# A change to a kernel

A Trainium2 kernel in raw Bass. Each change is traced through the code before it is run; then its result is given, and at the end why.

## The inputs

From the reference program:

~~~python
kernel_name = 'mk_conv_preact_d2_conv_nchw256_r4_c5e8cd'
~~~

The reference program's inputs, by name, type and shape:

~~~text
x: float32 [32, 64, 28, 28]
L0_conv_w1: float32 [256, 64, 3, 3]
L0_conv_bn1_scale: float32 [256]
L0_conv_bn1_bias: float32 [256]
L0_conv_bn1_mean: float32 [256]
L0_conv_bn1_var: float32 [256]
L0_conv_w2: float32 [256, 64, 3, 3]
L0_conv_bn2_scale: float32 [256]
L0_conv_bn2_bias: float32 [256]
L0_conv_bn2_mean: float32 [256]
L0_conv_bn2_var: float32 [256]
L0_conv_lambdas: float32 [4]
L1_conv_masks: float32 [8, 128, 128]
L1_conv_conv_w: float32 [1, 3, 7, 7]
L1_conv_in_gamma: float32 [64]
L1_conv_in_beta: float32 [64]
~~~

## The kernel

This version passes the check below. Parts that the changes do not touch are left out, as marked.

~~~python
from contextlib import ExitStack
import numpy as np
import concourse.bass as bass
from concourse import mybir
ALU = mybir.AluOpType
ACT = mybir.ActivationFunctionType
AX_X = mybir.AxisListType.X
F32 = mybir.dt.float32
BF16 = mybir.dt.bfloat16
F16 = mybir.dt.float16
P = 128
B, C, H, W = 32, 64, 28, 28
HW = H * W
HALF = HW // 2
RH = H // 2
NT = B // 2
# ... lines 17 to 20 left out
CH = 4
CP = CH * W
NJ = H // CH
MB, MH, MW = 8, 128, 128
KW = 7
NCH = 3
# ... lines 27 to 47 left out
LOW = 512 - HALF
AT_GROUP = 496
AT_ATT = 392
def wait(eng, sem, count):
    if count > 0:
        eng.wait_ge(sem, count)
def has(t):
    return 0 <= t < NT
def build(nc, x, w1, w2, par, scale1, masks, att_w, cst, sel, out):
    x_v = x.rearrange("(t i) c h w -> t (i c) (h w)", i=2)
    out_v = out.rearrange("(t i) c h w -> t (i c) (h w)", i=2)
    m_dram = nc.dram_tensor("mask_rows", (B, HW), F32, kind="Internal").ap()
# ... lines 60 to 62 left out
    with ctx:
        def sb(name, shape, dt):
            return ctx.enter_context(nc.sbuf_tensor(name, shape, dt))
# ... lines 66 to 76 left out
        RD = sb("RD", [P, 2, 2, 2, HW], F16)
        acc0 = sb("acc0", [P, 2, HW], F32)
# ... lines 79 to 85 stand in the diff
        dm = sb("dm", [P, 2, NT], F32)
        veps = sb("veps", [P, 2, NT], F32)
        nm1 = sb("nm1", [P, NT], F32)
        ve1 = sb("ve1", [P, NT], F32)
        r1 = sb("r1", [P, NT], F32)
        nmr1 = sb("nmr1", [P, NT], F32)
        dm2 = sb("dm2", [P, NT], F32)
        b1 = sb("b1", [P, NT], F32)
# ... lines 94 to 111 left out
        pv = sb("pv", [P, 4], F32)
        rs = sb("rs", [P, 4], F32)
# ... lines 114 to 126 left out
        kap = sb("kap", [P, 2], F32)
        kaps = sb("kaps", [P, 1], F32)
# ... lines 129 to 135 stand in the diff
        mhw = sb("mhw", [CP, MB + 2, NJ], F32)
        mlo = sb("mlo", [CP, MB, NJ], F32)
        mT = sb("mT", [CP, B, NJ], F32)
        mR = sb("mR", [CP, 2, CP], F32)
# ... lines 140 to 144 left out
        selz = late(11, W * CP, CH * KW).rearrange("p (w n) -> p w n", n=CP)
        scale_f = late(15, 2 * P)
        w1s = sb("w1s", [P, KS, 2 * P], F16)
        scale_s = sb("scale_s", [P, 2 * P], F16)
# ... lines 149 to 155 stand in the diff
        def inside(padded):
            at = padded[:, PW + 1:PW + 1 + (H - 1) * PW + W]
# ... lines 158 to 160 left out
        x_in = [sem(f"x_in{t}") for t in range(NT)]
        w1_in, w2_in, par_in, cst_in, mask_in, att_in = (
            sem(n) for n in ("w1_in", "w2_in", "par_in", "cst_in", "mask_in", "att_in"))
        cst_rest, scale_in, half_ones = sem("cst_rest"), sem("scale_in"), sem("half_ones")
        w1_signs, w1_ready, join_ready = sem("w1_signs"), sem("w1_ready"), sem("join_ready")
        w2_signs, w2_sums, w2_flips, w2_ready = (sem(n) for n in ("w2_signs", "w2_sums", "w2_flips", "w2_ready"))
        cleared, prep, prep_pow, bn1_ready = sem("cleared"), sem("prep"), sem("prep_pow"), sem("bn1_ready")
        parts_ready, mix_ready, beta_ready, beta_sum = (
            sem(n) for n in ("parts_ready", "mix_ready", "beta_ready", "beta_sum"))
        mask_h, mask_hs, mask_hw, mask_mix, mask_turned, mask_rows = (
            sem(n) for n in ("mask_h", "mask_hs", "mask_hw", "mask_mix", "mask_turned", "mask_rows"))
        mask_stored, band_made, band_ready, half_ready = (
            sem(n) for n in ("mask_stored", "band_made", "band_ready", "half_ready"))
# ... lines 174 to 178 left out
        var1, var2 = sem("var1"), sem("var2")
        rstd1, rstd2, shift2 = sem("rstd1"), sem("rstd2"), sem("shift2")
        bias1, shift1, square1 = sem("bias1"), sem("shift1"), sem("square1")
        signed, joined, packed = sem("signed"), sem("joined"), sem("packed")
        conv1_done, rounded1, whole1, parted1 = sem("conv1_done"), sem("rounded1"), sem("whole1"), sem("parted1")
        gated0, gated = sem("gated0"), sem("gated")
        conv2_done, rounded2, whole2, split = sem("conv2_done"), sem("rounded2"), sem("whole2"), sem("split")
        y_done, y_added, block_relu, x1_ready = (
            sem(n) for n in ("y_done", "y_added", "block_relu", "x1_ready"))
        mask_bc = [sem(f"mask_bc{i}") for i in range(2)]
        norm2, u_ready, turned, maxed, pooled, mask_col = (
            sem(n) for n in ("norm2", "u_ready", "turned", "maxed", "pooled", "mask_col"))
        att_done, sigm, att_stored = sem("att_done"), sem("sigm"), sem("att_stored")
        warm_ready, att_spread, picks_ready = sem("warm_ready"), sem("att_spread"), sem("picks_ready")
        att_bc = [sem(f"att_bc{i}") for i in range(2)]
        o_ready, o_last = sem("o_ready"), sem("o_last")
# ... lines 195 to 203 stand in the diff
        @block.sync
        def _(sp):
            def load_x(t):
                if has(t):
                    sp.dma_start(X[:, t, :], x_v[t]).then_inc(x_in[t], 16)
            def load_mask(t):
                if not has(t):
                    return
                wait(sp, u_ready, t - 1)
                for i in range(2):
                    sp.dma_start(mask_b[64 * i:64 * i + 64, t % 2, :],
                                 m_dram[t * 2 + i].partition_broadcast(64)).then_inc(mask_bc[t % 2], 16)
            def store_attention(t):
                if has(t) and t % 2:
                    sp.wait_ge(sigm, t // 2 + 1)
                    sp.dma_start(a_group[t // 2], att_s[:, :]).then_inc(att_stored, 16)
            def load_attention(t):
                if not has(t):
                    return
                sp.wait_ge(att_stored, (t // 2 + 1) * 16)
                wait(sp, o_ready, t - 1)
                for i in range(2):
                    sp.dma_start(att_b[64 * i:64 * i + 64, t % 2, :],
                                 a_dram[t * 2 + i].partition_broadcast(64)).then_inc(att_bc[t % 2], 16)
            def store_out(t):
                if not has(t):
                    return
                if t < POOL_SUMS:
                    sp.wait_ge(fin_added, t + 1)
                else:
                    sp.wait_ge(fin_last, t - POOL_SUMS + 1)
                sp.dma_start(out_v[t], o[:, t, :]).then_inc(stored, 16)
            load_x(0)
            for i in range(2):
                sp.dma_start(w1f[64 * i:64 * i + 64, :], w1).then_inc(w1_in, 16)
            load_x(1)
            sp.dma_start(mfull, masks.rearrange("b h w -> h b w")).then_inc(mask_in, 16)
            sp.dma_start(w2f, w2).then_inc(w2_in, 16)
# ... lines 242 to 248 stand in the diff
                sp.dma_start(m_dram.rearrange("(g b) (j n) -> g (b j) n", g=2, n=CP)[g], mR[:, g, :])\
                  .then_inc(mask_stored, 16)
# ... lines 251 to 264 stand in the diff
        def _(pool):
            def clear_borders():
                flat = S2[:, :, :, :].rearrange("p a q n -> p (a q) n")
                inside = flat[:, :, 2 * PW - 1:2 * PW + 1]
                sides = bass.AP(inside.tensor, inside.offset, [list(inside.ap[0]), list(inside.ap[1]),
                                                               [PW, H - 1], [1, 2]])
# ... lines 271 to 277 stand in the diff
                    for r in range(2):
                        for n in range(3):
                            pool.tensor_scalar(wa[:, i, r, n, :], cs[:, K_SEL:K_SEL + 64], part[:, n, r:r + 1],
                                               -GATE if i else 1.0, ALU.mult, ALU.mult).then_inc(mix_ready, 1)
            def power1(n):
# ... lines 283 to 288 stand in the diff
                pool.wait_ge(var2, t + 1)
                pool.tensor_tensor(r2[:, t:t + 1], ve2[:, t:t + 1], mhalf[:, 0:1], ALU.pow).then_inc(rstd2, 1)
                pool.wait_ge(rstd2, t + 1)
                pool.tensor_tensor(nmr2[:, t:t + 1], nm2[:, t:t + 1], r2[:, t:t + 1], ALU.mult).then_inc(shift2, 1)
            def make_u(t):
                if has(t):
                    pool.wait_ge(norm2, t + 1)
                    pool.wait_ge(mask_bc[t % 2], (t // 2 + 1) * 32)
                    pool.tensor_tensor(o[:, t, :], o[:, t, :], mask_b[:, t % 2, :], ALU.mult).then_inc(u_ready, 1)
# ... lines 298 to 305 stand in the diff
                    pool.wait_ge(u_ready, t + 1)
                    pool.wait_ge(att_bc[t % 2], (t // 2 + 1) * 32)
                    pool.tensor_tensor(o[:, t, :], o[:, t, :], att_b[:, t % 2, :], ALU.mult).then_inc(o_ready, 1)
            def add_x(t):
                if has(t):
                    pool.wait_ge(block_relu, t + 1)
                    pool.tensor_tensor(X[:, t, :], X[:, t, :], acc0[:, t % 2, :], ALU.add).then_inc(x1_ready, 1)
            def scale3(t):
# ... lines 314 to 317 left out
                pool.tensor_scalar(ve3[:, one], mv[:, 2, t, 1:2], EPS, None, ALU.add).then_inc(var3, 1)
                pool.wait_ge(var3, t + 1)
                pool.tensor_tensor(r3[:, one], ve3[:, one], mhalf[:, 0:1], ALU.pow).then_inc(rstd3, 1)
                pool.wait_ge(rstd3, t + 1)
                pool.tensor_tensor(nsc3[:, one], r3[:, one], ng5[:, :], ALU.mult).then_inc(nscale3, 1)
# ... lines 323 to 325 left out
                pool.tensor_scalar(sc3[:, one], nsc3[:, one], -1.0, None, ALU.mult).then_inc(scale3_ready, 1)
            def last_sum(t):
                if has(t):
                    pool.wait_ge(fin_relu, t + 1)
                    pool.tensor_tensor(o[:, t, :], o[:, t, :], X[:, t, :], ALU.add).then_inc(fin_added, 1)
            pool.memset(mhalf[:, :], -0.5).then_inc(half_ready, 1)
            pool.memset(E[:, :, :], 0.0).then_inc(cleared, 1)
# ... lines 333 to 367 stand in the diff
            scale3(15)
        @block.scalar
        def _(act):
            def sign_x(t):
                if not has(t):
                    return
                act.wait_ge(mean1, batch(t) + 1)
                wait(act, joined, t)
                act.activation(signs[:, :], X[:, t, :], ACT.Sign, bias=nm1[:, t:t + 1]).then_inc(signed, 1)
            def pack_signs(t):
                if not has(t):
                    return
                if t == 0:
                    act.wait_ge(cleared, 1)
                act.wait_ge(joined, t + 1)
                wait(act, conv1_done, t * 2 - 2)
                act.activation(inside(E[:, t % 2, :]), sums("join").rearrange("p (h w) -> p h w", w=W), ACT.Copy)\
                   .then_inc(packed, 1)
            def round_sums1(t, q):
                act.wait_ge(conv1_done, t * 2 + q + 1)
                wait(act, whole1, t * 2 + q)
# ... lines 389 to 391 left out
                wait(act, parted1, t * 2 + q - 1)
                wait(act, gated0, t * 2 + q - 1)
                act.activation(first[:, q, :], round1[:, :], ACT.Copy, bias=-ROUND).then_inc(whole1, 1)
            def round_sums2(t, hh):
                if not has(t):
                    return
                act.wait_ge(conv2_done, t * 2 + hh + 1)
                wait(act, whole2, t * 2 + hh - 1)
                wait(act, split, t * 2 + hh - 1)
                act.activation(round2[:, hh, :], sums(f"c2_{hh}"), ACT.Copy, bias=BASE - MID).then_inc(rounded2, 1)
            def move_back(t, hh):
                if not has(t):
                    return
                act.wait_ge(rounded2, t * 2 + hh + 1)
                wait(act, y_done, (t - 2) * 2 + hh + 1)
                act.activation(RD[:, t % 2, hh, 0, :], round2[:, hh, :], ACT.Copy, bias=-BASE).then_inc(whole2, 1)
            def relu_block(t):
                if has(t):
                    act.wait_ge(y_added, t + 1)
                    act.wait_ge(bias1, batch(t) + 1)
                    act.activation(acc0[:, t % 2, :], acc0[:, t % 2, :], ACT.Relu, bias=b1[:, t:t + 1])\
                       .then_inc(block_relu, 1)
            def normalise2(t):
                if has(t):
                    act.wait_ge(shift2, t + 1)
                    act.activation(o[:, t, :], X[:, t, :], ACT.Identity, bias=nmr2[:, t:t + 1],
                                   scale=r2[:, t:t + 1]).then_inc(norm2, 1)
            def sigmoid(t):
                if has(t) and t % 2:
                    act.wait_ge(att_done, t // 2 + 1)
# ... lines 422 to 427 stand in the diff
                if has(t):
                    act.wait_ge(scale3_ready, 2 * t + 2)
                    act.activation(o[:, t, :], o[:, t, :], ACT.Relu, bias=bi3[:, t:t + 1],
                                   scale=sc3[:, t:t + 1]).then_inc(fin_relu, 1)
            act.dma_start(prm[:, :], par).then_inc(par_in, 16)
# ... lines 433 to 439 stand in the diff
            act.activation(w1s[:, :, :].rearrange("p k o -> p (k o)"), w1f, ACT.Sign).then_inc(w1_signs, 1)
            act.wait_ge(scale_in, 16)
            act.activation(scale_s[:, :], scale_f, ACT.Sign).then_inc(w1_signs, 1)
            act.wait_ge(w2_in, 16)
            act.activation(w2s[:, :, :].rearrange("p s o -> p (s o)"), w2f, ACT.Sign).then_inc(w2_signs, 1)
            sign_x(1)
# ... lines 446 to 474 stand in the diff
            last_relu(14)
            last_relu(15)
        @block.vector
        def _(dve):
# ... lines 479 to 483 left out
            def stats_x(t):
                if has(t):
                    dve.wait_ge(x_in[t], 16)
                    stats_of(t, 0, X[:, t, :])
            def stats_x1(t):
                if has(t):
                    dve.wait_ge(x1_ready, t + 1)
                    stats_of(t, 1, X[:, t, :])
            def stats_o(t):
                if has(t):
                    if t < POOL_ATTENDS:
                        dve.wait_ge(o_ready, t + 1)
                    else:
                        dve.wait_ge(o_last, t - POOL_ATTENDS + 1)
                    stats_of(t, 2, o[:, t, :])
            def group_terms(n, a, z, nm, ve, mean, chain, count, var):
                ps = group_at(n, z - a).rearrange("p (t m) -> p m t", m=2)
                dve.tensor_scalar(nm[:, a:z], ps[:, 0, :], -1.0, None, ALU.mult).then_inc(mean, 1)
                dve.tensor_scalar(veps[:, n, a:z], ps[:, 1, :], EPS, None, ALU.add).then_inc(chain, 1)
                dve.tensor_tensor(dm[:, n, a:z], mv[:, n, a:z, 0], ps[:, 0, :], ALU.subtract).then_inc(chain, 1)
                dve.wait_ge(chain, 2 * count)
                if z - a == 1:
                    dve.scalar_tensor_tensor(ve[:, a:z], dm[:, n, a:z], dm[:, n, a:z], veps[:, n, a:z],
                                             ALU.mult, ALU.add).then_inc(var, 1)
                    return
                dve.tensor_tensor(dm2[:, a:z], dm[:, n, a:z], dm[:, n, a:z], ALU.mult).then_inc(square1, 1)
                dve.wait_ge(square1, count - 2)
                dve.tensor_tensor(ve[:, a:z], dm2[:, a:z], veps[:, n, a:z], ALU.add).then_inc(var, 1)
            def terms1(n):
                dve.wait_ge(group1, n + 1)
                group_terms(0, *BATCHES[n], nm1, ve1, mean1, steps1, n + 1, var1)
            def terms2(t):
# ... lines 516 to 529 stand in the diff
                   .then_inc(gated0, 1)
                dve.scalar_tensor_tensor(sums(f"c1_{q}"), first[:, q, :], -IMG, sums(f"c1_{q}"), ALU.mult, ALU.add)\
                   .then_inc(parted1, 1)
                dve.wait_ge(parted1, t * 2 + q + 1)
                wait(dve, conv2_done, t * 2 - 2)
                dve.scalar_tensor_tensor(inside(S2[:, t % 2, q, :]),
                                         sums(f"c1_{q}").rearrange("p (h w) -> p h w", w=W), thr[:, q:q + 1],
                                         gate0[:, q, :].rearrange("p (h w) -> p h w", w=W), ALU.is_gt, ALU.add)\
                   .then_inc(gated, 1)
            def split_sums(t, hh):
                if has(t):
                    dve.wait_ge(rounded2, t * 2 + hh + 1)
                    wait(dve, y_done, (t - 2) * 2 + hh + 1)
                    dve.scalar_tensor_tensor(RD[:, t % 2, hh, 1, :], round2[:, hh, :], BASE, sums(f"c2_{hh}"),
                                             ALU.subtract, ALU.subtract).then_inc(split, 1)
            def finish_block(t):
                if has(t):
                    dve.wait_ge(y_done, 2 * t + 2)
                    dve.wait_ge(rstd1, batch(t) + 1)
                    wait(dve, x1_ready, t - 1)
                    dve.scalar_tensor_tensor(acc0[:, t % 2, :], X[:, t, :], r1[:, t:t + 1], sums("y"),
                                             ALU.mult, ALU.add).then_inc(y_added, 1)
            def add_x(t):
# ... lines 553 to 566 stand in the diff
            def attend_last(t):
                dve.wait_ge(att_spread, t - POOL_ATTENDS + 1)
                dve.tensor_tensor(o[:, t, :], o[:, t, :], big[t % 2][:, LOW:LOW + HW], ALU.mult).then_inc(o_last, 1)
            def last_sum(t):
                dve.wait_ge(fin_relu, t + 1)
                dve.tensor_tensor(o[:, t, :], o[:, t, :], X[:, t, :], ALU.add).then_inc(fin_last, 1)
# ... lines 573 to 577 left out
            def scales():
                dve.wait_ge(prep_pow, 1)
# ... lines 580 to 595 left out
            def sign_weights():
                dve.wait_ge(w1_signs, 2)
                for s in range(KS):
                    dve.tensor_tensor(w1t[:, s, :], w1s[:, s, :], scale_s[:, :], ALU.mult).then_inc(w1_ready, 1)
            def flip_weights():
                dve.wait_ge(w2_sums, 1)
                dve.tensor_scalar(flip_row[:, :], small[0][:, 0:P], 0.0, 0.5, ALU.is_ge, ALU.subtract)\
                   .then_inc(w2_flips, 1)
                dve.wait_ge(w2_flips, 1)
                dve.scalar_tensor_tensor(w2t[:, :, :], w2s[:, :, :], 2.0 / GATE,
                                         flip_row[:, :].unsqueeze(1).to_broadcast([P, 9, P]),
                                         ALU.mult, ALU.mult).then_inc(w2_ready, 1)
# ... lines 608 to 629 left out
            def mask_work():
# ... lines 631 to 638 left out
                for r in range(n_r):
# ... lines 640 to 645 left out
                    dve.scalar_tensor_tensor(m_v[:, :, r, :], mhw[:, lo + 1:lo + 1 + MB, :], hi_w, mlo[:, :, :],
                                             ALU.mult, ALU.add).then_inc(mask_mix, 1)
                    dve.wait_ge(mask_mix, 2 * r + 2)
            def keep_mask_rows():
                dve.wait_ge(mask_turned, 1)
                for g in range(2):
                    dve.tensor_copy(mR[:, g, :], small[0][0:CP, CP * g:CP * (g + 1)]).then_inc(mask_rows, 1)
            def keep_band(i):
                dve.wait_ge(band_made, i + 1)
                n = NCH * 3 * CH
                dve.tensor_copy(band[:, :, RH * i:RH * (i + 1)],
                                small[i][0:CP, 0:RH * n].rearrange("p (w c) -> p c w", c=n)).then_inc(band_ready, 1)
            dve.memset(warm[:, :], 0.0).then_inc(warm_ready, 1)
# ... lines 659 to 663 left out
            dve.tensor_scalar(pv[:, :], prm[:, Q_VAR:Q_VAR + 4], EPS, None, ALU.add).then_inc(prep, 1)
            n_prep[0] += 1
            stats_x(0)
            terms1(0)
            dve.wait_ge(cst_in, 16)
            dve.tensor_copy(join_w[:, :], cs[:, K_JOIN:K_JOIN + P]).then_inc(join_ready, 1)
            stats_x(1)
            sign_weights()
            terms1(1)
# ... lines 673 to 724 stand in the diff
            stats_o(13)
            for t in range(POOL_ATTENDS, NT):
                attend_last(t)
                stats_o(t)
            for t in range(POOL_SUMS, NT):
                last_sum(t)
        @block.tensor
        def _(pe):
            def group_1(n):
# ... lines 734 to 755 stand in the diff
                mm.then_inc(joined, 1)
            def window(row0, dy, dx, src):
                at = (row0 + dy) * PW + dx
# ... lines 759 to 765 stand in the diff
                    for hh in range(2):
                        mm = pe.matmul(acc[:, LOW + HALF * hh:LOW + HALF * (hh + 1)],
                                       w1t[64 * hh:64 * hh + 64, s, q * P:(q + 1) * P],
                                       window(RH * hh, s // 3, s % 3, E[64 * hh:64 * hh + 64, t % 2, :]),
                                       start=(s == 0), stop=(s == KS - 1))
# ... lines 771 to 778 stand in the diff
                        for q in range(2):
                            mm = pe.matmul(acc[64 * q:64 * q + 64, LOW + HALF * r:LOW + HALF * (r + 1)],
                                           w2t[64 * r:64 * r + 64, s, 64 * q:64 * q + 64],
                                           window(RH * hh, s // 3, s % 3, S2[64 * r:64 * r + 64, t % 2, q, :]),
                                           start=(s == 0), stop=(s == 8))
                mm.then_inc(conv2_done, 1)
# ... lines 785 to 791 stand in the diff
                at = LOW + HALF * hh
                for m in range(6):
                    r, n = m // 3, m % 3
                    for i in range(2):
                        mm = pe.matmul(big[SLOT["y"]][64 * i:64 * i + 64, at:at + HALF], wa[:, i, r, n, :],
                                       RD[:, t % 2, hh, i, HALF * r:HALF * (r + 1)],
                                       start=(m == 0), stop=(m == 5))
                mm.then_inc(y_done, 1)
            def turn(t, n):
                if not has(t):
# ... lines 802 to 811 stand in the diff
                    at = (j - 3 * n) * (P + 2)
                    mm = pe.matmul(small[1 - n % 2][0:CP, at:at + P + 2], o[:, t, CP * j:CP * (j + 1)],
                                   cs[:, K_ID:K_ID + P + 2], start=True, stop=True)
                mm.then_inc(turned, 1)
            def attention(t):
                if not has(t) or t % 2 == 0:
                    return
                pe.wait_ge(pooled, t * 3 + 3)
                pe.wait_ge(mask_col, t + 1)
# ... lines 821 to 833 stand in the diff
                    pe.wait_ge(sigm, NT // 2)
                    pe.wait_ge(y_added, NT)
                for at in range(0, HW, CP):
                    row = at // CP * 4 + 2 * (t % 2)
                    for a, b in ((at, min(at + CP, HALF)), (max(at, HALF), at + CP)):
                        if a < b:
                            mm = pe.matmul(big[t % 2][:, LOW + a:LOW + b],
# ... lines 841 to 849 left out
            def resize_mask_w():
                pe.wait_ge(mask_hs, 1)
                pe.wait_ge(cst_rest, 16)
                pe.wait_ge(var1, 2)
# ... lines 854 to 857 left out
            def band_matrices(i):
                pe.wait_ge(att_in, 32)
                n = NCH * 3 * CH
                for w in range(RH):
                    mm = pe.matmul(small[i][0:CP, w * n:(w + 1) * n], selz[:, RH * i + w, :], atw[:, :],
                                   start=True, stop=True)
                mm.then_inc(band_made, 1)
            def turn_mask():
                pe.wait_ge(mask_mix, 8)
                for g in range(2):
                    mm = pe.matmul(small[0][0:CP, CP * g:CP * (g + 1)],
                                   mT[:, 16 * g:16 * g + 16, :].rearrange("p b j -> p (b j)"),
                                   cs[0:CP, K_ID:K_ID + CP], start=True, stop=True)
                mm.then_inc(mask_turned, 1)
# ... lines 872 to 883 left out
            def fold_beta():
                pe.wait_ge(beta_sum, 1)
                pe.wait_ge(cst_rest, 16)
# ... lines 887 to 955 stand in the diff
    f = np.float32
    inv = f(1.0) / f(n_out / n_in)
# ... lines 958 to 960 left out
    return (w / w.sum(axis=0, keepdims=True)).astype(f)
# ... lines 962 to 998 left out
        for dj in range(3):
# ... lines 1000 to 1015 left out
~~~

## The check

Each version is built for the chip and then run in the instruction-level simulator with its race detector on. The run must end, and the outputs must be finite and agree with the reference within bounds. A version can fail by a data race, a semaphore race, a deadlock, NaN or inf, wrong values, a read of memory that it has not written, or a refusal by the build. The simulator fills memory that was never written with NaN and refuses most reads of bytes that still belong to an earlier tile.

## Change 1, to the kernel above

~~~diff
--- before.py
+++ after.py
@@ -79,7 +79,7 @@
         mask_b = sb("mask_b", [P, 2, HW], F32)
         att_b = sb("att_b", [P, 2, HW], F32)
         picks = sb("picks", [4 * NJ, 4 * NJ, 64], F32)
-        red = sb("red", [CP, NCH, NJ + 2, 4], F32)
+        red = sb("red", [CP, 2, NCH, NJ + 2, 4], F32)
         att_s = sb("att_s", [4 * NJ, CP], F32)
         bnst = sb("bnst", [P, 3, NT, 2, 6], F32)
         mv = sb("mv", [P, 3, NT, 2], F32)
@@ -129,7 +129,7 @@
         beta = sb("beta", [P, 1], F32)
         g5 = sb("g5", [P, 2], F32)
         ng5 = sb("ng5", [P, 1], F32)
-        mhalf = sb("mhalf", [P, 4], F32)
+        mhalf = sb("mhalf", [P, 8], F32)
         warm = sb("warm", [P, HALF], F16)
         idle = sb("idle", [P, 4], F32)
         mh = sb("mh", [MW, MB, H], F32)
@@ -149,7 +149,7 @@
         w2s = sb("w2s", [P, 9, 2 * 64], F16)
         big = [ctx.enter_context(nc.psum_tensor(f"big{i}", [P, BIG], F32)) for i in range(3)]
         small = [ctx.enter_context(nc.psum_tensor(f"small{i}", [P, 512], F32)) for i in range(2)]
-        SLOT = {"c1_0": 0, "join": 0, "c1_1": 1, "c2_0": 1, "y": 2, "c2_1": 2}
+        SLOT = {"c2_0": 0, "c1_1": 0, "c1_0": 1, "y": 1, "c2_1": 2, "join": 2}
         def sums(name, first_half=0, halves=2):
             at = LOW + HALF * first_half
             return big[SLOT[name]][:, at:at + halves * HALF]
@@ -195,9 +195,12 @@
         var3, rstd3, nscale3, scale3_ready = sem("var3"), sem("rstd3"), sem("nscale3"), sem("scale3_ready")
         fin_relu, fin_added, fin_last = sem("fin_relu"), sem("fin_added"), sem("fin_last")
         stored = sem("stored")
-        BATCHES = [(0, 1), (1, 2), (2, 4), (4, 8), (8, 12), (12, 16)]
+        BATCHES = [(0, 1), (1, 2), (2, 6), (6, 10), (10, 16)]
+        BATCH_STEP = {2: 3, 6: 4}
+        X_STATS = {0: (6, 7), 1: (8, 9), 2: (10, 11), 3: (12, 13), 4: (14,), 5: (15,)}
         def batch(t):
             return next(n for n, (a, z) in enumerate(BATCHES) if a <= t < z)
+        POOL_MASKS = NT - 1
         POOL_ATTENDS = NT - 2
         POOL_SUMS = NT - 3
         block = ctx.enter_context(nc.Block())
@@ -242,7 +245,7 @@
             sp.dma_start(cs[:, K_FIRST:K_N], cst[:, K_FIRST:K_N]).then_inc(cst_rest, 16)
             sp.dma_start(selz, sel).then_inc(att_in, 16)
             sp.dma_start(atw[:, :], att_w).then_inc(att_in, 16)
-            for t in range(2, 7):
+            for t in range(2, NT):
                 load_x(t)
             for g in range(2):
                 sp.wait_ge(mask_rows, g + 1)
@@ -251,14 +254,16 @@
             sp.wait_ge(mask_stored, 32)
             load_mask(0)
             for k in range(1, NT):
-                load_x(k + 6)
                 load_mask(k)
-                store_out(k - 5)
-                store_attention(k - 2)
-                if k % 2:
+                store_attention(k - 3)
+                if k % 2 == 0:
+                    load_attention(k - 4)
                     load_attention(k - 3)
-                    load_attention(k - 2)
-            for t in range(NT - 5, NT):
+                store_out(k - 7)
+            store_attention(13)
+            load_attention(12)
+            load_attention(13)
+            for t in range(NT - 7, NT):
                 store_out(t)
             sp.wait_ge(stored, NT * 16)
         @block.gpsimd
@@ -271,7 +276,7 @@
                 pool.memset(flat[:, :, 0:PW + 1], 0.0).then_inc(cleared, 1)
                 pool.memset(flat[:, :, PAD - PW - 1:PAD], 0.0).then_inc(cleared, 1)
                 pool.memset(sides, 0.0).then_inc(cleared, 1)
-                pool.memset(red[:, :, :, :], 0.0).then_inc(cleared, 1)
+                pool.memset(red[:, :, :, :, :], 0.0).then_inc(cleared, 1)
             def mix_weights():
                 pool.wait_ge(parts_ready, 1)
                 for i in range(2):
@@ -283,6 +288,13 @@
                 a, z = BATCHES[n]
                 pool.wait_ge(var1, n + 1)
                 pool.tensor_tensor(r1[:, a:z], ve1[:, a:z], mhalf[:, 0:z - a], ALU.pow).then_inc(rstd1, 1)
+            def make_bias1(n):
+                a, z = BATCHES[n]
+                pool.wait_ge(beta_ready, 1)
+                pool.wait_ge(rstd1, n + 1)
+                pool.tensor_tensor(nmr1[:, a:z], nm1[:, a:z], r1[:, a:z], ALU.mult).then_inc(shift1, 1)
+                pool.wait_ge(shift1, n + 1)
+                pool.tensor_scalar(b1[:, a:z], nmr1[:, a:z], beta[:, :], None, ALU.add).then_inc(bias1, 1)
             def power2(t):
                 if not has(t):
                     return
@@ -298,8 +310,8 @@
             def mask_column(t):
                 if not has(t):
                     return
-                wait(pool, att_done, t // 2)
-                pool.tensor_copy(red[:, 2, 1:NJ + 1, 2 * (t % 2):2 * (t % 2) + 2].rearrange("p j b -> p b j"),
+                wait(pool, att_done, t // 2 - 1)
+                pool.tensor_copy(red[:, t // 2 % 2, 2, 1:NJ + 1, 2 * (t % 2):2 * (t % 2) + 2].rearrange("p j b -> p b j"),
                                  mT[:, 2 * t:2 * t + 2, :]).then_inc(mask_col, 1)
             def attend(t):
                 if has(t):
@@ -333,35 +345,38 @@
             pool.wait_ge(half_ready, 1)
             power1(0)
             pool.wait_ge(prep, 1)
-            pool.tensor_tensor(rs[:, :], pv[:, :], mhalf[:, :], ALU.pow).then_inc(prep_pow, 1)
+            pool.tensor_tensor(rs[:, :], pv[:, :], mhalf[:, 0:4], ALU.pow).then_inc(prep_pow, 1)
             clear_borders()
             power1(1)
             pool.wait_ge(cst_rest, 16)
             mix_weights()
+            power1(2)
+            for n in range(3):
+                make_bias1(n)
             pool.wait_ge(cleared, CLEARED)
             pool.wait_ge(mask_mix, 8)
             for k in range(1, NT):
-                if k % 4 == 3 or k == 1:
-                    if has(k + 1):
-                        power1(batch(k + 1))
-                power2(k - 2)
-                mask_column(k - 2)
-                make_u(k - 2)
-                scale3(k - 5)
+                attend(k - 5)
                 add_x(k - 1)
-                attend(k - 4)
-                last_sum(k - 5)
-            power2(14)
-            mask_column(14)
-            make_u(14)
-            scale3(11)
-            attend(12)
-            last_sum(11)
+                last_sum(k - 7)
+                scale3(k - 6)
+                if k in BATCH_STEP:
+                    power1(BATCH_STEP[k])
+                    make_bias1(BATCH_STEP[k])
+                power2(k - 1)
+                mask_column(k - 1)
+                make_u(k - 1)
+            attend(11)
+            scale3(10)
+            last_sum(9)
             power2(15)
             mask_column(15)
-            make_u(15)
+            attend(12)
+            scale3(11)
+            last_sum(10)
+            attend(13)
             scale3(12)
-            attend(13)
+            last_sum(11)
             scale3(13)
             last_sum(12)
             scale3(14)
@@ -422,6 +437,7 @@
                     wait(act, att_stored, t // 2 * 16)
                     act.activation(att_s[:, :], small[0][0:4 * NJ, AT_ATT:AT_ATT + CP], ACT.Sigmoid).then_inc(sigm, 1)
             def repeat_picks():
+                act.wait_ge(cst_rest, 16)
                 act.activation(picks[:, :, :], cs[0:4 * NJ, K_ID:K_ID + 4 * NJ].unsqueeze(2)
                                .to_broadcast([4 * NJ, 4 * NJ, 64]), ACT.Copy).then_inc(picks_ready, 1)
             def last_relu(t):
@@ -433,7 +449,7 @@
             act.dma_start(cs[:, 0:K_FIRST], cst[:, 0:K_FIRST]).then_inc(cst_in, 16)
             act.dma_start(scale_f, scale1.partition_broadcast(P)).then_inc(scale_in, 16)
             act.wait_ge(half_ready, 1)
-            act.activation(idle[:, :], mhalf[:, :], ACT.Sign)
+            act.activation(idle[:, :], mhalf[:, 0:4], ACT.Sign)
             sign_x(0)
             pack_signs(0)
             act.wait_ge(w1_in, 32)
@@ -446,29 +462,26 @@
             for q in range(2):
                 round_sums1(0, q)
             pack_signs(1)
-            round_sums2(0, 0)
-            move_back(0, 0)
-            for k in range(1, NT):
-                round_sums2(k - 1, 1)
-                move_back(k - 1, 1)
-                sign_x(k + 1)
-                round_sums1(k, 0)
-                normalise2(k - 2)
-                round_sums1(k, 1)
-                relu_block(k - 1)
-                pack_signs(k + 1)
-                last_relu(k - 5)
+            for k in range(NT):
                 round_sums2(k, 0)
                 move_back(k, 0)
-                sigmoid(k - 2)
-            round_sums2(15, 1)
-            move_back(15, 1)
-            normalise2(14)
-            relu_block(15)
-            last_relu(11)
-            act.wait_ge(cst_rest, 16)
+                if has(k + 1):
+                    round_sums1(k + 1, 0)
+                round_sums2(k, 1)
+                move_back(k, 1)
+                sigmoid(k - 3)
+                if has(k + 1):
+                    round_sums1(k + 1, 1)
+                sign_x(k + 2)
+                normalise2(k - 1)
+                pack_signs(k + 2)
+                last_relu(k - 6)
+                relu_block(k)
+            sigmoid(13)
+            last_relu(10)
             repeat_picks()
             normalise2(15)
+            last_relu(11)
             last_relu(12)
             sigmoid(15)
             last_relu(13)
@@ -516,14 +529,6 @@
                 if has(t):
                     dve.wait_ge(group2, t + 1)
                     group_terms(1, t, t + 1, nm2, ve2, mean2, steps2, t + 1, var2)
-            def make_bias1(n):
-                a, z = BATCHES[n]
-                if n == 0:
-                    dve.wait_ge(beta_ready, 1)
-                dve.wait_ge(rstd1, n + 1)
-                dve.tensor_tensor(nmr1[:, a:z], nm1[:, a:z], r1[:, a:z], ALU.mult).then_inc(shift1, 1)
-                dve.wait_ge(shift1, n + 1)
-                dve.tensor_scalar(b1[:, a:z], nmr1[:, a:z], beta[:, :], None, ALU.add).then_inc(bias1, 1)
             def gates(t, q):
                 dve.wait_ge(whole1, t * 2 + q + 1)
                 dve.tensor_scalar(gate0[:, q, :], first[:, q, :], thr[:, q:q + 1], GATE, ALU.is_gt, ALU.mult)\
@@ -553,14 +558,19 @@
                 dve.wait_ge(block_relu, t + 1)
                 dve.wait_ge(x1_ready, t)
                 dve.tensor_tensor(X[:, t, :], X[:, t, :], acc0[:, t % 2, :], ALU.add).then_inc(x1_ready, 1)
+            def make_u(t):
+                dve.wait_ge(norm2, t + 1)
+                dve.wait_ge(mask_bc[t % 2], (t // 2 + 1) * 32)
+                dve.wait_ge(u_ready, t)
+                dve.tensor_tensor(o[:, t, :], o[:, t, :], mask_b[:, t % 2, :], ALU.mult).then_inc(u_ready, 1)
             def reduce_chunks(t, n):
                 if not has(t):
                     return
                 dve.wait_ge(turned, t * 3 + n + 1)
-                wait(dve, att_done, t // 2)
+                wait(dve, att_done, t // 2 - 1)
                 j0, nj = 3 * n, min(3, NJ - 3 * n)
                 ps = small[1 - n % 2][0:CP, 0:nj * (P + 2)].rearrange("p (j m) -> p j m", m=P + 2)
-                dst = [red[:, c, 1 + j0:1 + j0 + nj, 2 * (t % 2):2 * (t % 2) + 2] for c in range(2)]
+                dst = [red[:, t // 2 % 2, c, 1 + j0:1 + j0 + nj, 2 * (t % 2):2 * (t % 2) + 2] for c in range(2)]
                 dve.tensor_reduce(dst[1], ps[:, :, 0:P].rearrange("p j (i c) -> p j i c", i=2), AX_X, ALU.max)\
                    .then_inc(maxed, 1)
                 dve.tensor_copy(dst[0], ps[:, :, P:P + 2]).then_inc(pooled, 1)
@@ -673,52 +683,49 @@
             keep_mask_h()
             scales()
             thresholds()
+            stats_x(2)
             dve.wait_ge(cleared, CLEARED)
-            for q in range(2):
-                gates(0, q)
-                if q == 0:
-                    flip_weights()
-                    mask_work()
+            gates(0, 0)
+            flip_weights()
+            mask_work()
+            gates(0, 1)
             mix_scales()
+            for t in range(3, 6):
+                stats_x(t)
             keep_beta()
-            make_bias1(0)
-            make_bias1(1)
-            stats_x(2)
-            stats_x(3)
-            split_sums(0, 0)
-            keep_band(0)
-            for k in range(1, NT):
-                if k in (1, 3, 7, 11):
-                    terms1(batch(k + 1))
-                split_sums(k - 1, 1)
-                terms2(k - 2)
-                stats_o(k - 5)
-                gates(k, 0)
-                finish_block(k - 1)
-                if k == 1:
+            terms1(2)
+            for k in range(NT):
+                stats_o(k - 6)
+                split_sums(k, 0)
+                if k in BATCH_STEP:
+                    terms1(BATCH_STEP[k])
+                stats_x1(k - 1)
+                reduce_chunks(k - 2, 0)
+                if has(k + 1):
+                    gates(k + 1, 0)
+                if k == 0:
+                    keep_band(0)
+                    keep_band(1)
+                split_sums(k, 1)
+                terms2(k - 1)
+                if k == 0:
                     keep_mask_rows()
-                    keep_band(1)
-                gates(k, 1)
-                for n in range(3):
-                    reduce_chunks(k - 2, n)
-                if k in (1, 3, 7, 11):
-                    make_bias1(batch(k + 1))
-                if k < 3:
-                    stats_x(2 * k + 2)
-                    stats_x(2 * k + 3)
-                else:
-                    stats_x(k + 5)
-                split_sums(k, 0)
-                stats_x1(k - 1)
-            split_sums(15, 1)
-            terms2(14)
-            stats_o(11)
-            finish_block(15)
-            for n in range(3):
-                reduce_chunks(14, n)
+                if has(k + 1):
+                    gates(k + 1, 1)
+                finish_block(k)
+                reduce_chunks(k - 2, 1)
+                reduce_chunks(k - 2, 2)
+                for t in X_STATS.get(k, ()):
+                    stats_x(t)
+            stats_o(10)
             add_x(15)
             stats_x1(15)
+            reduce_chunks(14, 0)
             terms2(15)
+            stats_o(11)
+            reduce_chunks(14, 1)
+            reduce_chunks(14, 2)
+            make_u(15)
             stats_o(12)
             for n in range(3):
                 reduce_chunks(15, n)
@@ -734,22 +741,23 @@
                 a, z = BATCHES[n]
                 pe.wait_ge(local[0], z)
                 wait(pe, var1, n)
-                wait(pe, pooled, 3 * (a - 3))
+                if n >= 3:
+                    wait(pe, pooled, 3 * (a - 6))
                 pe.matmul(group_at(0, z - a), cs[:, K_PAIR:K_PAIR + P],
                           mv[:, 0, a:z, :].rearrange("p t m -> p (t m)"), start=True, stop=True).then_inc(group1, 1)
             def group_2(t):
                 if not has(t):
                     return
                 pe.wait_ge(local[1], t + 1)
-                wait(pe, pooled, 3 * t - 1)
-                wait(pe, sigm, t // 2)
+                wait(pe, pooled, 3 * t - 4)
+                wait(pe, sigm, (t - 1) // 2)
                 pe.matmul(group_at(1), cs[:, K_PAIR:K_PAIR + P], mv[:, 1, t, :], start=True, stop=True)\
                   .then_inc(group2, 1)
             def join(t):
                 if not has(t):
                     return
                 pe.wait_ge(signed, t + 1)
-                wait(pe, gated, 2 * t - 1)
+                wait(pe, split if t > 1 else packed, 2 * t - 2 if t > 1 else t)
                 for hh in range(2):
                     mm = pe.matmul(sums("join", hh, 1), join_w[:, :], signs[:, HALF * hh:HALF * (hh + 1)],
                                    start=True, stop=True)
@@ -759,7 +767,9 @@
                 return bass.AP(src.tensor, src.offset + at, [list(src.ap[0]), [PW, RH], [1, W]])
             def conv1(t, q):
                 pe.wait_ge(packed, t + 1)
-                if q == 1:
+                if q == 0:
+                    wait(pe, y_added, t - 1)
+                else:
                     wait(pe, split, 2 * t - 1)
                 acc = big[SLOT[f"c1_{q}"]]
                 for s in range(KS):
@@ -771,8 +781,8 @@
                 mm.then_inc(conv1_done, 1)
             def conv2(t, hh):
                 pe.wait_ge(gated, 2 * t + 2)
-                if hh == 1:
-                    wait(pe, y_added, t)
+                if hh == 1 and has(t + 1):
+                    pe.wait_ge(packed, t + 2)
                 acc = big[SLOT[f"c2_{hh}"]]
                 for s in range(9):
                     for r in range(2):
@@ -785,7 +795,9 @@
             def mix(t, hh):
                 if not has(t):
                     return
-                pe.wait_ge(split, 2 * t + 2)
+                pe.wait_ge(split, 2 * t + hh + 1)
+                if has(t + 1):
+                    pe.wait_ge(gated, 2 * t + 3)
                 pe.wait_ge(whole2, 2 * t + hh + 1)
                 if t == 0 and hh == 0:
                     pe.wait_ge(mix_ready, 12)
@@ -802,10 +814,11 @@
                     return
                 if n == 0:
                     pe.wait_ge(u_ready, t + 1)
-                    pe.wait_ge(var1, batch(min(t + 3, NT - 1)) + 1)
+                    wait(pe, var1, sum(k <= t + 2 for k in BATCH_STEP) + 3)
                     wait(pe, pooled, t * 3)
                 elif n == 1:
-                    pe.wait_ge(var2, t + 1)
+                    wait(pe, var2, t + 1 if t == 14 else min(t + 2, NT))
+                    wait(pe, sigm, t // 2)
                 else:
                     pe.wait_ge(pooled, t * 3 + 1)
                 for j in range(3 * n, min(3 * n + 3, NJ)):
@@ -821,13 +834,13 @@
                 for m in range(9):
                     c, dj = m // 3, m % 3
                     mm = pe.matmul(small[0][0:4 * NJ, AT_ATT:AT_ATT + CP],
-                                   red[:, c, dj:dj + NJ, :].rearrange("p j b -> p (j b)"),
+                                   red[:, t // 2 % 2, c, dj:dj + NJ, :].rearrange("p j b -> p (j b)"),
                                    band[:, m * CH:(m + 1) * CH, :].rearrange("p k w -> p (k w)"),
                                    start=(m == 0), stop=(m == 8))
                 mm.then_inc(att_done, 1)
-            def keep_clock(n):
+            def keep_clock(n, slot):
                 for _ in range(n):
-                    pe.matmul(big[2][:, LOW:512], warm[:, 0:P], warm[:, :], start=True, stop=True)
+                    pe.matmul(big[slot][:, LOW:512], warm[:, 0:P], warm[:, :], start=True, stop=True)
             def spread_attention(t):
                 if t == POOL_ATTENDS:
                     pe.wait_ge(picks_ready, 1)
@@ -887,69 +900,66 @@
                 pe.matmul(small[1][:, 0:1], cs[:, K_FOLD:K_FOLD + P], kaps[:, :],
                           start=True, stop=True).then_inc(beta_sum, 1)
             pe.wait_ge(warm_ready, 1)
-            keep_clock(16)
+            keep_clock(16, 0)
             pe.wait_ge(cst_in, 16)
             group_1(0)
-            keep_clock(5)
+            keep_clock(5, 0)
             pe.wait_ge(join_ready, 1)
             join(0)
             group_1(1)
             resize_mask()
-            keep_clock(6)
+            keep_clock(6, 0)
             pe.wait_ge(w1_ready, KS)
             conv1(0, 0)
             sum_weights(False)
             conv1(0, 1)
             resize_mask_w()
+            join(1)
             sum_weights(True)
-            join(1)
             pe.wait_ge(w2_ready, 1)
-            conv2(0, 0)
-            fold_beta()
-            pe.wait_ge(w2_flips, 1)
-            band_matrices(0)
-            conv2(0, 1)
-            pe.wait_ge(beta_ready, 1)
-            group_1(2)
-            for k in range(1, NT):
-                conv1(k, 0)
-                if k == 2:
-                    pe.wait_ge(mask_rows, 2)
-                group_2(k - 2)
-                conv1(k, 1)
-                if k == 1:
-                    pe.wait_ge(band_ready, 1)
-                    turn_mask()
+            for k in range(NT):
+                conv2(k, 0)
+                if k == 0:
+                    fold_beta()
+                    pe.wait_ge(beta_ready, 1)
+                    group_1(2)
+                if k in BATCH_STEP:
+                    group_1(BATCH_STEP[k])
+                if has(k + 1):
+                    conv1(k + 1, 0)
+                if k == 0:
+                    pe.wait_ge(w2_flips, 1)
+                    band_matrices(0)
                     pe.wait_ge(var1, 3)
                     band_matrices(1)
-                mix(k - 1, 0)
-                mix(k - 1, 1)
-                join(k + 1)
-                if k == 2:
+                attention(k - 3)
+                turn(k - 2, 0)
+                conv2(k, 1)
+                if k == 1:
+                    pe.wait_ge(mask_rows, 2)
+                group_2(k - 1)
+                if has(k + 1):
+                    conv1(k + 1, 1)
+                if k == 0:
                     pe.wait_ge(band_ready, 2)
-                for n in range(3):
-                    turn(k - 2, n)
-                conv2(k, 0)
-                conv2(k, 1)
-                attention(k - 2)
-                if k == 1:
-                    pe.wait_ge(band_ready, 2)
-                if k in (2, 6, 10):
-                    group_1(batch(k + 2))
-            group_2(14)
-            mix(15, 0)
-            mix(15, 1)
+                    turn_mask()
+                for hh in range(2):
+                    mix(k, hh)
+                turn(k - 2, 1)
+                turn(k - 2, 2)
+                join(k + 2)
+            attention(13)
             for n in range(3):
                 turn(14, n)
-            pe.wait_ge(y_added, NT)
-            keep_clock(8)
+            pe.wait_ge(split, 2 * NT)
+            keep_clock(8, 2)
             group_2(15)
-            keep_clock(10)
+            keep_clock(10, 2)
             for n in range(3):
                 turn(15, n)
-            keep_clock(3)
+            keep_clock(3, 2)
             attention(15)
-            keep_clock(2)
+            keep_clock(2, 2)
             for t in range(POOL_ATTENDS, NT):
                 spread_attention(t)
 def resize_weights(n_in, n_out):
~~~

### Trace

Step 1. Hunks in order.
- `red` gains a pair dimension of 2; `mhalf` widens to 8.
- `SLOT`: big[0] holds c2_0 and c1_1, big[1] holds c1_0 and y, big[2] holds c2_1 and join.
- `BATCHES` becomes five groups, with `BATCH_STEP`, `X_STATS`, `POOL_MASKS`.
- SP: all x loads go up front; attention and output stores move by iterations.
- Pool: 5-D memset of `red`, `make_bias1` moved from DVE, `mask_column` waits one pair less, loop reordered.
- ACT: loop reordered; the `cst_rest` wait moves into `repeat_picks`.
- DVE: `make_u(15)` new, `red` indexed by `t // 2 % 2`, loop reordered.
- PE: waits of group_1, group_2, join, conv1, conv2, mix, turn change; `keep_clock` takes a slot; loop reordered.

Step 2. big[0]. `conv1(t,1)` waits `split, 2 * t - 1`. For t=1 that is 1, so split_sums(0,0) has read c2_0(0), and that split itself follows `rounded2`, so ACT has read it too. `conv2(t,0)` waits gated 2t+2, hence c1_1(t) is used up. Both hand-overs are covered for t=8 (split 15, gated 18) and t=15 (29, 32).

Step 3. big[1]. `conv1(t,0)` waits `y_added, t - 1`: conv1(8,0) runs in k=7 and needs y(6) read, count 7. `mix(t,·)` waits gated 2t+3, which is gates(t+1,0). Is y(14) protected at mix(15,0), where no conv1(16,0) exists and `has(t + 1)` drops the gated wait? group_2(14), earlier on PE, waits `local[1]` 15; stats_x1(14) needs x1_ready 15, which needs block_relu 15, which needs y_added 15. That chain protects it.

Step 4. big[2]. `join(k+2)` waits split 2t-2 = 2k+2, so c2_1(k) is consumed; join(1) waits packed 1. `conv2(t,1)` waits packed t+2, so join(t+1) is read. For conv2(15,1) the wait is skipped: the last contents are c2_1(14), and mix(14,1) waited split 30. The final `keep_clock(8, 2)` follows `split, 2 * NT`. The early `keep_clock(…, 0)` writes are followed only by PE writes in big[0].

Step 5. small[0]: PE order in trip k is attention(k-3), group_2(k-1), turn(k-2,1). `group_at` is left out; the waits fit group 0 in small[1] and group 1 in small[0]. At k=4, group_2(3) waits pooled 5 (reduce(1,1)) and sigm 1 (attention(1)). turn(2,1) waits var2 4, covering group_2(3), and sigm 1. At k=2, what orders group_2(1) after the reads of group_2(0)? turn(0,0) waited u_ready 1, which follows norm2, shift2 and var2 1. At k=1, `mask_rows` 2 guards turn_mask's data.

Step 6. The tail looks suspicious: turn(14,1) writes small[0], then group_2(15) waits only pooled 41, while reduce(14,1) is 44. Can PE write during that read? DVE order is `reduce_chunks(14, 0)`, `terms2(15)`, `stats_o(11)`, `reduce_chunks(14, 1)`, and terms2(15) waits group2 16. So the reduce starts only after the group matmul completed. The PSUM page says `first_mm` clears bits and not data, so turn(14,1)'s columns survive. turn(14,2) needs pooled 43, from reduce(14,0), which precedes terms2(15): no cycle. turn(15,0) waits pooled 45 and turn(15,1) waits var2 16.

Step 7. small[1]. group_1(2) follows `beta_ready` 1 and needs local[0] 6; stats_x(2) to stats_x(5) precede `keep_beta`. band_matrices(1) follows var1 3. group_1(3) at k=2 needs local[0] 10: k=0 and k=1 give x 6 to 9. turn(0,0) waits var1 1+3=4. group_1(4) at k=6 waits pooled 12, that is t=3 complete, and local[0] 16, with x 10 to 15 done by k=5. turn(4,0) waits var1 5. The widest batch takes 12 columns, 496 to 508, within a bank if it starts at `AT_GROUP`.

Step 8. Batch counters. `square1` waits count-2: 1, 2, 3 for the three wide batches. Pool's `shift1` runs 1 to 5, in order. Pool's `power1(2)` waits var1 3, which depends on parts before it; of DVE's calls, mix_weights ahead of it waits only for mix_scales. `mhalf[:, 0:z - a]` reaches 6 of 8, all memset. `nm1` is read on Pool after var1, whose DVE increment comes later on a queue that the PSUM page calls strict FIFO.

Step 9. `red` double buffer. reduce(t) and mask_column(t) wait att_done t//2-1: for t=4 that is 1, so pair 0 has been read before its half is reused. attention reads `t // 2 % 2`, the same half. The zero borders of both halves come from the single memset, so `CLEARED` is unchanged. The memset has four contiguous free dims; the SBUF page speaks of a 4-D tensor layout with partitions from dim 0, which leaves this legal.

Step 10. Loading all x early: does a `late(...)` buffer lie in `X`? Its definition is left out. w1f takes about 3 slots of 784 floats, w2f 2, mfull 2, selz 4, scale_f 1. That fits slots 4 to 15, and the earlier code already loaded x 4 to 6 without a wait. The printed lines therefore point to `o`, whose slots are written much later.

Step 11. Deadlock, trip k=8. PE turn(6,0) needs make_u(6), Pool k=7. conv2(8,1) needs packed 10, ACT k=7. group_2(7) needs stats_x1(7), DVE k=8, on add_x(7), Pool k=8, on relu_block(7), ACT k=7. ACT normalise2(7) needs power2(7), Pool k=8, on terms2(7), DVE k=8 after split(8,1); ACT issued round_sums2(8,1) earlier. last_relu(2) needs scale3(2), Pool k=8, on stats_o(2), DVE k=8, on attend(2), Pool k=7. No back edge appears. At k=0, keep_mask_rows needs turn_mask, which needs conv1(1,1) on PE, split 1 and band_ready 2, the last two earlier on DVE.

Step 12. SP. At k=6, load_attention(3) needs o_ready 2, attend(1) at the head of Pool k=6, whose data SP loaded at k=4. load_mask(7) serves make_u(7) in Pool k=8. After the loop SP loads 12 and 13 and stores outputs 9 to 15; none is missed. attend(13) follows o_ready 12, from attend(11).

Step 13. Tail of the others. DVE make_u(15) waits u_ready 15, so the two engines' increments are ordered, and mask_bc[1] at 256. power2(15) on Pool waits var2 16, given before DVE reaches stats_o(12), which needs attend(12) after it. ACT's normalise2(15) precedes the relus that need later Pool work. spread_attention waits y_added 16 and sigm 8; big[0] was released by split 32.

Step 14. Nothing found stands as a fault. The riskiest new access is group_2(15) beside turn(14,1)'s unread data; `terms2(15)` ahead of `reduce_chunks(14, 1)` closes it. What remains open is the left-out `late`, `group_at` and weight-sum lines and the uncounted SBUF total, with growth of under 500 bytes. The forecast is a pass.

Verdict before the run: it passes the check (chance of passing: 83 in 100).

### Result

The version passed the check. It also gave the right result on a Trainium2 chip.

## Why change 1 passed

A near version failed with a data race:

~~~text
PsumBankConflict: PSUM bank conflict (core 0): PE WRITE(big2) and the earlier Activation READ(big2) both use PSUM bank 4, partitions 0-31, and nothing orders them: the earlier instruction is Activation instruction #6 and engine PE is only synchronized with Activation instructions through #5.
Prior Instruction I-679 : ACT Activation wait:S[joined]>=1 out=[dt.float16@E_set+31:[[1800, 128], [30, 28], [1, 28]]] in=[dt.float32@big2_set+120:[[1024, 128], [1, 784]], 0, 1, 0] func=ActivationFunctionType.Copy  update:S[packed]++1
[cut]
~~~

From that version to this one:

~~~diff
--- before.py
+++ after.py
@@ -839,7 +839,7 @@
                                    start=(m == 0), stop=(m == 8))
                 mm.then_inc(att_done, 1)
-            def keep_clock(n):
+            def keep_clock(n, slot):
                 for _ in range(n):
-                    pe.matmul(big[2][:, LOW:512], warm[:, 0:P], warm[:, :], start=True, stop=True)
+                    pe.matmul(big[slot][:, LOW:512], warm[:, 0:P], warm[:, :], start=True, stop=True)
             def spread_attention(t):
                 if t == POOL_ATTENDS:
@@ -901,13 +901,13 @@
                           start=True, stop=True).then_inc(beta_sum, 1)
             pe.wait_ge(warm_ready, 1)
-            keep_clock(16)
+            keep_clock(16, 0)
             pe.wait_ge(cst_in, 16)
             group_1(0)
-            keep_clock(5)
+            keep_clock(5, 0)
             pe.wait_ge(join_ready, 1)
             join(0)
             group_1(1)
             resize_mask()
-            keep_clock(6)
+            keep_clock(6, 0)
             pe.wait_ge(w1_ready, KS)
             conv1(0, 0)
@@ -952,12 +952,13 @@
             for n in range(3):
                 turn(14, n)
-            keep_clock(8)
+            pe.wait_ge(split, 2 * NT)
+            keep_clock(8, 2)
             group_2(15)
-            keep_clock(10)
+            keep_clock(10, 2)
             for n in range(3):
                 turn(15, n)
-            keep_clock(3)
+            keep_clock(3, 2)
             attention(15)
-            keep_clock(2)
+            keep_clock(2, 2)
             for t in range(POOL_ATTENDS, NT):
                 spread_attention(t)
~~~

The easiest place to break was big[2] at start-up. The change moves `"join": 2`, and the kernel before it kept `join` in big[0] while `keep_clock` wrote big[2]; that separation was its only protection, since `keep_clock` waits for nothing.

In the near version `keep_clock` still wrote `big[2][:, LOW:512]`. The message shows PE writing bank 4 against Activation #6, which waits joined 1, reads big2 from column 120 and raises `packed`: this is `pack_signs(0)`. The PE instruction is not named. It is likely the call `keep_clock(6)`, the first printed PE write to big[2] after `join(0)`; the later `join(1)` waits `packed` 1.

In this version the three early calls pass slot 0. No printed ACT or DVE instruction reads big[0] before `conv1(0, 1)`, itself a PE write, so nothing collides. The late calls keep slot 2. There `split` 32 is required, and `split_sums` itself waits `rounded2`, so both readers of c2_1(15) are finished. `mix(15, 1)` had already waited for 32.

The deciding rule is in the message and on the PSUM page: two engines on one bank and quadrant must be ordered.

The trace in hindsight. The forecast was right. Step 4 decided it, though in one sentence: the early `keep_clock(…, 0)` writes meet only PE writes in big[0]. It did not say that slot 2 would have met `pack_signs(0)`, which is the near version's fault, and step 14 ranked `group_2(15)` as riskiest instead. Steps 5 and 7 leaned on the left-out `group_at`, and step 10 guessed at the left-out `late`. The pass settles for the simulator the doubts about the early x loads and the SBUF total; the right result on the chip is separate evidence.

To carry over. When a PSUM slot map is changed, list every writer that names a buffer by a fixed index, warm-up matmuls included, and check each against the readers of the buffer's new tenant.
